# GpSimd stage that splits the probabilities into three bf16 parts: copies replaced by two-input multiplies with a constant tile

A Trainium2 kernel in raw Bass, reviewed for correctness before it was run.

## The reference

~~~python
import numpy as np
import jax
import jax.numpy as jnp
def _softmax(x, axis=-1):
    return jax.nn.softmax(x, axis=axis)
def _gelu(x):
    return jax.nn.gelu(x, approximate=True)
def _silu(x):
    return jax.nn.silu(x)
def _sigmoid(x):
    return jax.nn.sigmoid(x)
def _layernorm(x, axis=-1, eps=1e-05):
    m = jnp.mean(x, axis=axis, keepdims=True)
    v = jnp.var(x, axis=axis, keepdims=True)
    return (x - m) / jnp.sqrt(v + eps)
def _scatter_add(tgt, idx, src, axis=0):
    return tgt.at[idx].add(src)
def _segment_sum(src, seg, n):
    return jax.ops.segment_sum(src, seg, n)
kernel_name = 'mk_rec_standalone_d1_rec_r8_e1a572'
def setup_inputs(seed: int=0):
    np.random.seed(seed)
    _w = jnp.asarray
    def _rec_inputs():
        import jax
        import jax.numpy as jnp
        _rk = jax.random.key(seed)
        r_last_memory = -0.00493535 + 1.00056 * jax.random.normal(jax.random.fold_in(_rk, 1), (2048, 64), jnp.float32)
        r_all_memory = -0.000612844 + 1.00049 * jax.random.normal(jax.random.fold_in(_rk, 2), (2048, 50, 64), jnp.float32)
        r_seq_item = jnp.stack([jax.random.randint(jax.random.fold_in(jax.random.fold_in(_rk, 3), 0), (2048,), 41, 39933, jnp.int32), jax.random.randint(jax.random.fold_in(jax.random.fold_in(_rk, 3), 1), (2048,), 63, 4989, jnp.int32), jax.random.randint(jax.random.fold_in(jax.random.fold_in(_rk, 3), 2), (2048,), 38, 5000, jnp.int32), jax.random.randint(jax.random.fold_in(jax.random.fold_in(_rk, 3), 3), (2048,), 101, 39979, jnp.int32), jax.random.randint(jax.random.fold_in(jax.random.fold_in(_rk, 3), 4), (2048,), 89, 39994, jnp.int32), jax.random.randint(jax.random.fold_in(jax.random.fold_in(_rk, 3), 5), (2048,), 34, 39958, jnp.int32), jax.random.randint(jax.random.fold_in(jax.random.fold_in(_rk, 3), 6), (2048,), 40, 39975, jnp.int32), jax.random.randint(jax.random.fold_in(jax.random.fold_in(_rk, 3), 7), (2048,), 42, 39988, jnp.int32), jax.random.randint(jax.random.fold_in(jax.random.fold_in(_rk, 3), 8), (2048,), 2, 39974, jnp.int32), jax.random.randint(jax.random.fold_in(jax.random.fold_in(_rk, 3), 9), (2048,), 49, 39949, jnp.int32), jax.random.randint(jax.random.fold_in(jax.random.fold_in(_rk, 3), 10), (2048,), 59, 39959, jnp.int32), jax.random.randint(jax.random.fold_in(jax.random.fold_in(_rk, 3), 11), (2048,), 16, 39997, jnp.int32), jax.random.randint(jax.random.fold_in(jax.random.fold_in(_rk, 3), 12), (2048,), 110, 4987, jnp.int32), jax.random.randint(jax.random.fold_in(jax.random.fold_in(_rk, 3), 13), (2048,), 72, 39966, jnp.int32), jax.random.randint(jax.random.fold_in(jax.random.fold_in(_rk, 3), 14), (2048,), 112, 39977, jnp.int32), jax.random.randint(jax.random.fold_in(jax.random.fold_in(_rk, 3), 15), (2048,), 59, 39987, jnp.int32), jax.random.randint(jax.random.fold_in(jax.random.fold_in(_rk, 3), 16), (2048,), 62, 39918, jnp.int32), jax.random.randint(jax.random.fold_in(jax.random.fold_in(_rk, 3), 17), (2048,), 17, 39863, jnp.int32), jax.random.randint(jax.random.fold_in(jax.random.fold_in(_rk, 3), 18), (2048,), 9, 39975, jnp.int32), jax.random.randint(jax.random.fold_in(jax.random.fold_in(_rk, 3), 19), (2048,), 7, 39923, jnp.int32), jax.random.randint(jax.random.fold_in(jax.random.fold_in(_rk, 3), 20), (2048,), 20, 39948, jnp.int32), jax.random.randint(jax.random.fold_in(jax.random.fold_in(_rk, 3), 21), (2048,), 30, 39988, jnp.int32), jax.random.randint(jax.random.fold_in(jax.random.fold_in(_rk, 3), 22), (2048,), 17, 39972, jnp.int32), jax.random.randint(jax.random.fold_in(jax.random.fold_in(_rk, 3), 23), (2048,), 19, 4997, jnp.int32), jax.random.randint(jax.random.fold_in(jax.random.fold_in(_rk, 3), 24), (2048,), 55, 5000, jnp.int32), jax.random.randint(jax.random.fold_in(jax.random.fold_in(_rk, 3), 25), (2048,), 78, 39998, jnp.int32), jax.random.randint(jax.random.fold_in(jax.random.fold_in(_rk, 3), 26), (2048,), 32, 39967, jnp.int32), jax.random.randint(jax.random.fold_in(jax.random.fold_in(_rk, 3), 27), (2048,), 8, 39993, jnp.int32), jax.random.randint(jax.random.fold_in(jax.random.fold_in(_rk, 3), 28), (2048,), 100, 39935, jnp.int32), jax.random.randint(jax.random.fold_in(jax.random.fold_in(_rk, 3), 29), (2048,), 40, 39939, jnp.int32), jax.random.randint(jax.random.fold_in(jax.random.fold_in(_rk, 3), 30), (2048,), 32, 39969, jnp.int32), jax.random.randint(jax.random.fold_in(jax.random.fold_in(_rk, 3), 31), (2048,), 9, 4999, jnp.int32), jax.random.randint(jax.random.fold_in(jax.random.fold_in(_rk, 3), 32), (2048,), 3, 39989, jnp.int32), jax.random.randint(jax.random.fold_in(jax.random.fold_in(_rk, 3), 33), (2048,), 17, 39997, jnp.int32), jax.random.randint(jax.random.fold_in(jax.random.fold_in(_rk, 3), 34), (2048,), 35, 39953, jnp.int32), jax.random.randint(jax.random.fold_in(jax.random.fold_in(_rk, 3), 35), (2048,), 47, 39995, jnp.int32), jax.random.randint(jax.random.fold_in(jax.random.fold_in(_rk, 3), 36), (2048,), 11, 39967, jnp.int32), jax.random.randint(jax.random.fold_in(jax.random.fold_in(_rk, 3), 37), (2048,), 20, 39918, jnp.int32), jax.random.randint(jax.random.fold_in(jax.random.fold_in(_rk, 3), 38), (2048,), 112, 39986, jnp.int32), jax.random.randint(jax.random.fold_in(jax.random.fold_in(_rk, 3), 39), (2048,), 6, 39937, jnp.int32), jax.random.randint(jax.random.fold_in(jax.random.fold_in(_rk, 3), 40), (2048,), 116, 4996, jnp.int32), jax.random.randint(jax.random.fold_in(jax.random.fold_in(_rk, 3), 41), (2048,), 3, 39965, jnp.int32), jax.random.randint(jax.random.fold_in(jax.random.fold_in(_rk, 3), 42), (2048,), 5, 39958, jnp.int32), jax.random.randint(jax.random.fold_in(jax.random.fold_in(_rk, 3), 43), (2048,), 20, 39979, jnp.int32), jax.random.randint(jax.random.fold_in(jax.random.fold_in(_rk, 3), 44), (2048,), 55, 39988, jnp.int32), jax.random.randint(jax.random.fold_in(jax.random.fold_in(_rk, 3), 45), (2048,), 50, 39974, jnp.int32), jax.random.randint(jax.random.fold_in(jax.random.fold_in(_rk, 3), 46), (2048,), 1, 39990, jnp.int32), jax.random.randint(jax.random.fold_in(jax.random.fold_in(_rk, 3), 47), (2048,), 65, 39994, jnp.int32), jax.random.randint(jax.random.fold_in(jax.random.fold_in(_rk, 3), 48), (2048,), 2, 39934, jnp.int32), jax.random.randint(jax.random.fold_in(jax.random.fold_in(_rk, 3), 49), (2048,), 8, 39935, jnp.int32)], axis=1)
        return (r_last_memory, r_all_memory, r_seq_item)
    r_last_memory, r_all_memory, r_seq_item = _rec_inputs()
    def _L0_rec_setup():
        import jax, jax.numpy as jnp
        import numpy as np
        HIDDEN = 64
        SEQ_LEN = 50
        NUM_ITEM = 5000
        BATCH = 1024
        key = jax.random.key(seed)
        ks = jax.random.split(key, 8)
        all_memory = jax.random.normal(ks[0], (BATCH, SEQ_LEN, HIDDEN), dtype=jnp.float32)
        last_memory = jax.random.normal(ks[1], (BATCH, HIDDEN), dtype=jnp.float32)
        seq_item = jax.random.randint(ks[2], (BATCH, SEQ_LEN), 0, NUM_ITEM)
        s = 1.0 / np.sqrt(HIDDEN)
        Wr = jax.random.normal(ks[3], (HIDDEN, HIDDEN), dtype=jnp.float32) * s
        Ur = jax.random.normal(ks[4], (HIDDEN, HIDDEN), dtype=jnp.float32) * s
        Vr_w = jax.random.normal(ks[5], (HIDDEN,), dtype=jnp.float32) * s
        Vr_b = jnp.zeros((), dtype=jnp.float32)
        return {'all_memory': all_memory, 'last_memory': last_memory, 'seq_item': seq_item, 'Wr': Wr, 'Ur': Ur, 'Vr_w': Vr_w, 'Vr_b': Vr_b}
    _L0_rec_all = _L0_rec_setup()
    _L0_rec_in = {k: v for k, v in _L0_rec_all.items() if k in ('Wr', 'Ur', 'Vr_w', 'Vr_b')}
    del _L0_rec_all
    return {'r_last_memory': r_last_memory, 'r_all_memory': r_all_memory, 'r_seq_item': r_seq_item, 'L0_rec_Wr': _L0_rec_in['Wr'], 'L0_rec_Ur': _L0_rec_in['Ur'], 'L0_rec_Vr_w': _L0_rec_in['Vr_w'], 'L0_rec_Vr_b': _L0_rec_in['Vr_b']}
def reference(r_last_memory, r_all_memory, r_seq_item, L0_rec_Wr, L0_rec_Ur, L0_rec_Vr_w, L0_rec_Vr_b):
    import jax
    import jax.numpy as jnp
    def _L0_rec_ref(all_memory, last_memory, seq_item, Wr, Ur, Vr_w, Vr_b):
        import jax, jax.numpy as jnp
        import numpy as np
        HIDDEN = 64
        SEQ_LEN = 50
        NUM_ITEM = 5000
        BATCH = 1024
        a = jnp.einsum('bsh,kh->bsk', all_memory, Ur)
        l = jnp.einsum('bh,kh->bk', last_memory, Wr)
        h = jnp.tanh(a + l[:, None, :])
        scores = jnp.einsum('bsh,h->bs', h, Vr_w) + Vr_b
        probs = jax.nn.softmax(scores, axis=-1)
        B = probs.shape[0]
        out = jnp.zeros((B, NUM_ITEM), dtype=probs.dtype)
        out = out.at[jnp.arange(B)[:, None], seq_item].add(probs)
        return out
    y = _L0_rec_ref(r_all_memory, r_last_memory, r_seq_item, L0_rec_Wr, L0_rec_Ur, L0_rec_Vr_w, L0_rec_Vr_b)
    return y
_drawn_inputs = setup_inputs
def setup_inputs(seed=0):
    import zlib
    import numpy as np
    out = dict(_drawn_inputs(seed))
    spreads = {}
    factors = {}
    for name, (base, spread) in spreads.items():
        noise = np.random.default_rng([zlib.crc32(name.encode()), seed]).standard_normal(out[name].shape)
        drawn = base * np.exp(spread * noise) if base else spread * noise
        out[name] = jnp.asarray(drawn.astype(out[name].dtype))
    for name, factor in factors.items():
        out[name] = (out[name] * factor).astype(out[name].dtype)
    return out
~~~

## The kernel before

This version passed the check below.

~~~python
from contextlib import ExitStack
import concourse.bass as bass
from concourse import mybir
F32 = mybir.dt.float32
BF16 = mybir.dt.bfloat16
I32 = mybir.dt.int32
ALU = mybir.AluOpType
ACT = mybir.ActivationFunctionType
AX = mybir.AxisListType
BATCH, SEQ, HID, ITEMS = 2048, 50, 64, 5000
P = 128
PAIR = 2 * SEQ
SUPERS = BATCH // (2 * P)
CHUNKS = PAIR // 2
GROUPS = -(-CHUNKS // 4)
RUN = 128
MAJORS = ITEMS // RUN
TAIL = ITEMS - MAJORS * RUN
WIDTH = RUN + TAIL
ROWS = 2 * MAJORS
PARTS = 3
BATCH_PAIRS = 8
SLOTS = P // BATCH_PAIRS
UNITS = (3, 3, 2)
NU = len(UNITS)
AB = 4
STAGES = 4
HEAD = 9
HEAD_SLOT = SLOTS - HEAD
X_PIECES = ((0, 4), (4, 8), (8, GROUPS))
STORES = 3
def chunks_of(g):
    return range(4 * g, min(4 * g + 4, CHUNKS))
def group_at(j, slot, lag):
    at = slot - lag
    if -HEAD <= at < GROUPS - HEAD:
        s, g = j + 1, at + HEAD
    elif at >= HEAD_SLOT:
        s, g = j + 2, at - HEAD_SLOT
    else:
        return None
    if isinstance(j, int) and not 0 <= s < SUPERS:
        return None
    return s, g
def number(s, g):
    return GROUPS * s + g
def freed(s, g):
    return number(s, g) - (1 if g else 0)
def wait(eng, sem, value):
    if not isinstance(value, int) or value > 0:
        eng.wait_ge(sem, value)
def steps(eng, last, body):
    with eng.Fori(0, last) as j:
        body(j)
    for j in range(last, SUPERS):
        body(j)
def build(nc, last_memory, all_memory, seq_item, Wr, Ur, Vr_w, Vr_b, out):
    x_dram = all_memory.rearrange("(t p r) s h -> t p (r s h)", p=P, r=2)
    last_dram = last_memory.rearrange("(t p r) h -> p t (r h)", p=P, r=2)
    item_dram = seq_item.rearrange("(t p r) s -> p t (r s)", p=P, r=2)
    out_rows = out.rearrange("(t i g r) n -> t i r g n", i=SLOTS, g=BATCH_PAIRS, r=2)
    with ExitStack() as ctx:
        def sb(name, shape, dt=F32):
            return ctx.enter_context(nc.sbuf_tensor(name, shape, dt))
        def bank(name):
            return ctx.enter_context(nc.psum_tensor(name, [P, 512], F32))
        def sem(name):
            return ctx.enter_context(nc.semaphore(name))
        ident = sb("ident", [P, P])
        w_nat = sb("w_nat", [P, 3, P])
        w_t = sb("w_t", [P, 3, P])
        v_col = sb("v_col", [P, 1])
        v_w = sb("v_w", [P, 4, 32])
        vb_col = sb("vb_col", [P, 1])
        iota_a = sb("iota_a", [P, ROWS], BF16)
        iota_b = sb("iota_b", [P, WIDTH], BF16)
        last_nat = sb("last_nat", [P, SUPERS, P])
        last_t = sb("last_t", [P, SUPERS, P])
        lt = sb("lt", [P, 2, SUPERS, P])
        item = sb("item", [P, SUPERS, PAIR], I32)
        it_f = sb("it_f", [P, SUPERS, PAIR])
        it_neg = sb("it_neg", [P, SUPERS, PAIR])
        it_code = sb("it_code", [P, SUPERS, PAIR])
        it_minor = sb("it_minor", [P, SUPERS, PAIR])
        codes_t = sb("codes_t", [PAIR, SUPERS, 2, P], BF16)
        x = sb("x", [P, PAIR * HID])
        xt = sb("xt", [P, 2, 512])
        z = sb("z", [P, 2, 512])
        h = sb("h", [P, 2, 512])
        s_sb = sb("s_sb", [P, 512])
        sc = sb("sc", [P, PAIR])
        sc_max = sb("sc_max", [P, 2])
        sc_sub = sb("sc_sub", [P, PAIR])
        e = sb("e", [P, PAIR])
        e_sum = sb("e_sum", [P, 2])
        e_inv = sb("e_inv", [P, 2])
        prob = sb("prob", [P, PAIR])
        prob_t = sb("prob_t", [PAIR, P])
        rest1 = sb("rest1", [PAIR, P])
        rest2 = sb("rest2", [PAIR, P])
        parts = sb("parts", [PAIR, PARTS, P], BF16)
        parts2 = sb("parts2", [PAIR, P, PARTS, 2], BF16)
        codes2 = sb("codes2", [PAIR, 2, P, 2], BF16)
        oh = sb("oh", [PAIR, 2, BATCH_PAIRS, ROWS], BF16)
        a_w = [sb(f"a_w{i}", [PAIR, BATCH_PAIRS, PARTS, ROWS], BF16) for i in range(AB)]
        b_w = [sb(f"b_w{i}", [PAIR, BATCH_PAIRS, WIDTH], BF16) for i in range(AB)]
        stage = [sb(f"stage{i}", [ROWS, BATCH_PAIRS, WIDTH]) for i in range(STAGES)]
        xt_ps = bank("xt_ps")
        a_ps = [bank(f"a_ps{i}") for i in range(2)]
        s_ps = bank("s_ps")
        misc_ps = bank("misc_ps")
        out_ps = [bank(f"out_ps{i}") for i in range(NU)]
        zeroed = sem("zeroed")
        consts = sem("consts")
        w_loaded = sem("w_loaded")
        small_loaded = sem("small_loaded")
        last_loaded = sem("last_loaded")
        item_loaded = sem("item_loaded")
        v_ready = sem("v_ready")
        setup_ps = sem("setup_ps")
        setup_sb = sem("setup_sb")
        item_step = sem("item_step")
        codes_ps = sem("codes_ps")
        codes_sb = sem("codes_sb")
        x_loaded = [sem(f"x_loaded{i}") for i in range(len(X_PIECES))]
        xt_full = sem("xt_full")
        xt_ready = sem("xt_ready")
        a_full = sem("a_full")
        z_ready = sem("z_ready")
        h_ready = sem("h_ready")
        h_used = sem("h_used")
        s_ready = sem("s_ready")
        st_full = sem("st_full")
        softmax_step = sem("softmax_step")
        e_ready = sem("e_ready")
        pt_full = sem("pt_full")
        pt_ready = sem("pt_ready")
        part_step = sem("part_step")
        spread = sem("spread")
        oh_ready = sem("oh_ready")
        ab_ready = sem("ab_ready")
        out_full = sem("out_full")
        out_ready = sem("out_ready")
        stored = [sem(f"stored{i}") for i in range(STAGES)]
        block = ctx.enter_context(nc.Block())
        @block.sync
        def _(sp):
            def load_x(s, piece):
                g0, g1 = X_PIECES[piece]
                lo, hi = 4 * g0 * P, min(4 * g1, CHUNKS) * P
                sp.dma_start(x[:, lo:hi], x_dram[s, :, lo:hi]).then_inc(x_loaded[piece], 16)
            def reload_x(s, piece):
                if isinstance(s, int) and s >= SUPERS:
                    return
                sp.wait_ge(xt_full, number(s - 1, X_PIECES[piece][1]))
                load_x(s, piece)
            def body(j, scatter=True):
                for slot in range(SLOTS):
                    if slot == 4:
                        reload_x(j + 2, 2)
                    if scatter:
                        buf = slot % STAGES
                        sp.wait_ge(out_ready, NU + NU * (SLOTS * j + slot + 1))
                        for r in range(2):
                            rows = out_rows[j, slot, r, :, 0:MAJORS * RUN].rearrange("g (m c) -> m g c", c=RUN)
                            sp.dma_start(rows, stage[buf][MAJORS * r:MAJORS * (r + 1), :, 0:RUN])\
                              .then_inc(stored[buf], 16)
                        sp.dma_start(out_rows[j, slot, :, :, MAJORS * RUN:ITEMS],
                                     stage[buf][MAJORS - 1:ROWS:MAJORS, :, RUN:WIDTH]).then_inc(stored[buf], 16)
                    if slot == HEAD_SLOT + 4:
                        reload_x(j + 3, 0)
                    if slot == HEAD_SLOT + 8:
                        reload_x(j + 3, 1)
            for piece in range(len(X_PIECES)):
                load_x(0, piece)
            reload_x(1, 0)
            reload_x(1, 1)
            body(-1, scatter=False)
            steps(sp, SUPERS - 3, body)
            for buf in range(STAGES):
                sp.wait_ge(stored[buf], 16 * STORES * SUPERS * (SLOTS // STAGES))
        @block.gpsimd
        def _(pool):
            pool.memset(w_nat[:, :, :], 0.0)
            pool.memset(v_w[:, :, :], 0.0).then_inc(zeroed, 1)
            pool.memset(ident[:, :], 0.0).then_inc(consts, 1)
            pool.wait_ge(consts, 1)
            pool.affine_select(out=ident[:, :], in_=ident[:, :], compare_op=ALU.not_equal, fill=1.0, base=0,
                               pattern=[[-1, P]], channel_multiplier=1).then_inc(consts, 1)
            pool.iota(iota_a[:, :], pattern=[[1, ROWS]], base=0, channel_multiplier=0,
                      allow_small_or_imprecise_dtypes=True)
            pool.iota(iota_b[:, :], pattern=[[1, WIDTH]], base=0, channel_multiplier=0,
                      allow_small_or_imprecise_dtypes=True).then_inc(consts, 1)
            def body(j):
                s = j + 1
                if isinstance(s, int) and s >= SUPERS:
                    return
                pool.wait_ge(pt_ready, s + 1)
                wait(pool, spread, 2 * s)
                pool.tensor_copy(parts[:, 0, :], prob_t[:, :]).then_inc(part_step, 1)
                pool.wait_ge(part_step, 5 * s + 1)
                pool.tensor_tensor(rest1[:, :], prob_t[:, :], parts[:, 0, :], ALU.subtract).then_inc(part_step, 1)
                pool.wait_ge(part_step, 5 * s + 2)
                pool.tensor_copy(parts[:, 1, :], rest1[:, :]).then_inc(part_step, 1)
                pool.wait_ge(part_step, 5 * s + 3)
                pool.tensor_tensor(rest2[:, :], rest1[:, :], parts[:, 1, :], ALU.subtract).then_inc(part_step, 1)
                pool.wait_ge(part_step, 5 * s + 4)
                pool.tensor_copy(parts[:, 2, :], rest2[:, :]).then_inc(part_step, 1)
            body(-1)
            steps(pool, SUPERS - 1, body)
        @block.scalar
        def _(act):
            act.wait_ge(zeroed, 1)
            for r in range(2):
                half = slice(HID * r, HID * (r + 1))
                act.dma_start(w_nat[half, 0, half], Ur).then_inc(w_loaded, 16)
                for item_of_block in range(2):
                    act.dma_start(w_nat[HID * item_of_block:HID * (item_of_block + 1), 1 + r, half], Wr)\
                       .then_inc(w_loaded, 16)
            act.dma_start(last_nat[:, :, :], last_dram).then_inc(last_loaded, 16)
            for r in range(2):
                act.dma_start(v_col[HID * r:HID * (r + 1), :], Vr_w.rearrange("(h a) -> h a", a=1))\
                   .then_inc(small_loaded, 16)
            act.dma_start(vb_col[:, :], Vr_b.rearrange("(b a) -> b a", a=1).to_broadcast((P, 1)))\
               .then_inc(small_loaded, 16)
            act.dma_start(item[:, :, :], item_dram).then_inc(item_loaded, 16)
            act.wait_ge(setup_ps, 1)
            act.activation(w_t[:, :, :], misc_ps[:, 0:3 * P], ACT.Copy).then_inc(setup_sb, 1)
            for half in range(2):
                act.wait_ge(setup_ps, 2 + half)
                act.activation(last_t[:, 4 * half:4 * half + 4, :], a_ps[half][:, :], ACT.Copy).then_inc(setup_sb, 1)
            for k in range(4):
                r, half = k // 2, k % 2
                act.wait_ge(setup_ps, 4 + k)
                act.activation(lt[:, r, 4 * half:4 * half + 4, :], out_ps[k % NU][:, :], ACT.Copy)\
                   .then_inc(setup_sb, 1)
            def body(j, scatter=True, slots=range(SLOTS)):
                s = j + 1
                chain = not isinstance(s, int) or 0 <= s < SUPERS
                for slot in slots:
                    if (at := group_at(j, slot, 0)) is not None:
                        g, n = at[1], len(chunks_of(at[1])) * P
                        act.wait_ge(xt_full, number(*at) + 1)
                        wait(act, a_full, freed(*at))
                        act.activation(xt[:, g % 2, 0:n], xt_ps[:, 0:n], ACT.Copy).then_inc(xt_ready, 1)
                    if chain and slot == 7:
                        act.wait_ge(h_used, number(s, GROUPS))
                        wait(act, st_full, s)
                        act.activation(s_sb[:, :], s_ps[:, :], ACT.Identity, bias=vb_col[:, 0:1]).then_inc(s_ready, 1)
                    if chain and slot == 10:
                        act.wait_ge(softmax_step, 6 * s + 3)
                        act.activation(e[:, :], sc_sub[:, :], ACT.Exp).then_inc(e_ready, 1)
                    if chain and slot == 12:
                        act.wait_ge(pt_full, s + 1)
                        wait(act, part_step, 5 * s)
                        act.activation(prob_t[:, :], misc_ps[0:PAIR, 0:P], ACT.Copy).then_inc(pt_ready, 1)
                    if scatter:
                        buf, at_pair = slot % STAGES, 0
                        act.wait_ge(stored[buf], 16 * STORES * ((SLOTS // STAGES) * j + slot // STAGES))
                        for u, n in enumerate(UNITS):
                            act.wait_ge(out_full, NU * AB + NU * (SLOTS * j + slot) + u + 1)
                            act.activation(stage[buf][:, at_pair:at_pair + n, :], out_ps[u][0:ROWS, 0:n * WIDTH],
                                           ACT.Copy).then_inc(out_ready, 1)
                            at_pair += n
                    if (at := group_at(j, slot, 2)) is not None:
                        g, n = at[1], len(chunks_of(at[1])) * P
                        act.wait_ge(z_ready, number(*at) + 1)
                        wait(act, h_used, freed(*at))
                        act.activation(h[:, g % 2, 0:n], z[:, g % 2, 0:n], ACT.Tanh).then_inc(h_ready, 1)
            body(-2, scatter=False, slots=range(HEAD_SLOT, SLOTS))
            for t in range(SUPERS):
                act.wait_ge(codes_ps, t + 1)
                act.activation(codes_t[:, t, :, :], out_ps[t % NU][0:PAIR, 0:2 * P], ACT.Copy).then_inc(codes_sb, 1)
            act.sem_inc(out_ready, NU)
            body(-1, scatter=False)
            steps(act, SUPERS - 2, body)
        @block.vector
        def _(dve):
            def item_math():
                done = [0]
                def link(ins):
                    done[0] += 1
                    ins.then_inc(item_step, 1)
                    return done[0]
                dve.wait_ge(item_loaded, 16)
                link(dve.tensor_copy(it_f[:, :, :], item[:, :, :]))
                yield
                dve.wait_ge(item_step, done[0])
                link(dve.tensor_scalar(it_neg[:, :, :], it_f[:, :, :], 0.0, float(ITEMS), ALU.is_lt, ALU.mult))
                yield
                dve.wait_ge(item_step, done[0])
                link(dve.tensor_tensor(it_f[:, :, :], it_f[:, :, :], it_neg[:, :, :], ALU.add))
                yield
                dve.wait_ge(item_step, done[0])
                link(dve.tensor_scalar(it_f[:, :, :], it_f[:, :, :], -1.0, float(ITEMS), ALU.max, ALU.min))
                yield
                dve.wait_ge(item_step, done[0])
                link(dve.tensor_scalar(it_neg[:, :, :], it_f[:, :, :], 1.0 / RUN, -(RUN - 1) / (2.0 * RUN),
                                       ALU.mult, ALU.add))
                yield
                dve.wait_ge(item_step, done[0])
                link(dve.tensor_scalar(it_neg[:, :, :], it_neg[:, :, :], ROUND, None, ALU.add))
                yield
                dve.wait_ge(item_step, done[0])
                link(dve.tensor_scalar(it_neg[:, :, :], it_neg[:, :, :], -ROUND, 0.0, ALU.add, ALU.max))
                yield
                dve.wait_ge(item_step, done[0])
                link(dve.tensor_scalar(it_neg[:, :, :], it_neg[:, :, :], float(MAJORS - 1), None, ALU.min))
                yield
                dve.wait_ge(item_step, done[0])
                flat = "p t q -> p (t q)"
                link(dve.scalar_tensor_tensor(it_minor[:, :, :].rearrange(flat), it_neg[:, :, :].rearrange(flat),
                                              -float(RUN), it_f[:, :, :].rearrange(flat), ALU.mult, ALU.add))
                dve.tensor_copy(it_code[:, :, 0:SEQ], it_neg[:, :, 0:SEQ])
                link(dve.tensor_scalar(it_code[:, :, SEQ:PAIR], it_neg[:, :, SEQ:PAIR], float(MAJORS), None,
                                       ALU.add))
                assert done[0] == ITEM_STEPS
                yield
            def add_last(s, g):
                cs = chunks_of(g)
                dve.wait_ge(a_full, number(s, g) + 1)
                wait(dve, h_ready, freed(s, g))
                for r in range(2):
                    own = [c for c in cs if c // (CHUNKS // 2) == r]
                    if not own:
                        continue
                    lo, n = own[0] - cs[0], len(own)
                    view = lambda ap: ap[:, lo * P:(lo + n) * P].rearrange("p (c q) -> p c q", q=P)
                    ins = dve.tensor_tensor(view(z[:, g % 2, :]), view(a_ps[g % 2]),
                                            lt[:, r, s, :].unsqueeze(1).to_broadcast((P, n, P)), ALU.add)
                ins.then_inc(z_ready, 1)
            def softmax_head(s):
                dve.wait_ge(st_full, s + 1)
                wait(dve, softmax_step, 6 * s)
                for t in range(4):
                    for_j = 4 if t < 3 else 1
                    for_c = 4 if t < 3 else 2
                    src = misc_ps[:, :].rearrange("p (c j m) -> p j c m", c=4, j=4)
                    dst = sc[:, 32 * t:32 * t + 8 * for_j if t < 3 else PAIR]
                    ins = dve.tensor_copy(dst.rearrange("p (j c m) -> p j c m", j=for_j, c=for_c),
                                          src[:, 0:for_j, 0:for_c, 2 * t:2 * t + 2])
                ins.then_inc(softmax_step, 1)
                by_row = lambda ap: ap[:, :].rearrange("p (r s) -> p r s", r=2)
                dve.wait_ge(softmax_step, 6 * s + 1)
                dve.tensor_reduce(sc_max[:, :], by_row(sc), AX.X, ALU.max).then_inc(softmax_step, 1)
                dve.wait_ge(softmax_step, 6 * s + 2)
                dve.tensor_tensor(by_row(sc_sub), by_row(sc), sc_max[:, :].unsqueeze(2).to_broadcast((P, 2, SEQ)),
                                  ALU.subtract).then_inc(softmax_step, 1)
            def softmax_tail(s):
                by_row = lambda ap: ap[:, :].rearrange("p (r s) -> p r s", r=2)
                dve.wait_ge(e_ready, s + 1)
                dve.tensor_reduce(e_sum[:, :], by_row(e), AX.X, ALU.add).then_inc(softmax_step, 1)
                dve.wait_ge(softmax_step, 6 * s + 4)
                dve.reciprocal(e_inv[:, :], e_sum[:, :]).then_inc(softmax_step, 1)
                dve.wait_ge(softmax_step, 6 * s + 5)
                wait(dve, pt_full, s)
                dve.tensor_tensor(by_row(prob), by_row(e), e_inv[:, :].unsqueeze(2).to_broadcast((P, 2, SEQ)),
                                  ALU.mult).then_inc(softmax_step, 1)
            def spread_parts(j):
                dve.wait_ge(part_step, 5 * (j + 1))
                wait_own(ab_ready, SLOTS * j)
                dve.tensor_copy(parts2[:, :, :, :],
                                parts[:, :, :].rearrange("k c q -> k q c").unsqueeze(3)
                                .to_broadcast((PAIR, P, PARTS, 2))).then_inc(spread, 1)
                dve.tensor_copy(codes2[:, :, :, :],
                                codes_t[:, j, :, :].unsqueeze(3).to_broadcast((PAIR, 2, P, 2))).then_inc(spread, 1)
                dve.wait_ge(spread, 2 * (j + 1))
            def wait_own(own, value):
                dve.wait_ge(own, value)
            def make_ab(j, i):
                n = SLOTS * j + i
                pairs = slice(BATCH_PAIRS * i, BATCH_PAIRS * (i + 1))
                kg = (PAIR, BATCH_PAIRS)
                dve.wait_ge(out_full, NU * (n + 1))
                two = "k (m a) -> k m a"
                ia = iota_a[0:PAIR, :].rearrange(two, a=2).unsqueeze(1).to_broadcast((*kg, ROWS // 2, 2))
                code = codes2[:, 0, pairs, :].unsqueeze(2).to_broadcast((*kg, ROWS // 2, 2))
                dve.tensor_tensor(oh[:, i % 2, :, :].rearrange("k g (m a) -> k g m a", a=2), ia, code,
                                  ALU.is_equal).then_inc(oh_ready, 1)
                ib = iota_b[0:PAIR, :].rearrange(two, a=2).unsqueeze(1).to_broadcast((*kg, WIDTH // 2, 2))
                minor = codes2[:, 1, pairs, :].unsqueeze(2).to_broadcast((*kg, WIDTH // 2, 2))
                dve.tensor_tensor(b_w[i % AB][:, :, :].rearrange("k g (m a) -> k g m a", a=2), ib, minor,
                                  ALU.is_equal)
                dve.wait_ge(oh_ready, n + 1)
                shape = (*kg, PARTS, ROWS // 2, 2)
                plain = oh[:, i % 2, :, :].rearrange("k g (m a) -> k g m a", a=2).unsqueeze(2).to_broadcast(shape)
                weight = parts2[:, pairs, :, :].unsqueeze(3).to_broadcast(shape)
                dve.tensor_tensor(a_w[i % AB][:, :, :, :].rearrange("k g c (m a) -> k g c m a", a=2), plain, weight,
                                  ALU.mult).then_inc(ab_ready, 1)
            def body(j, scatter=True, slots=range(SLOTS), between=None):
                s = j + 1
                chain = not isinstance(s, int) or 0 <= s < SUPERS
                if scatter:
                    spread_parts(j)
                for slot in slots:
                    if scatter:
                        make_ab(j, slot)
                    if (at := group_at(j, slot, 2)) is not None:
                        add_last(*at)
                    if between is not None:
                        next(between, None)
                    if chain and slot == 9:
                        softmax_head(s)
                    if chain and slot == 11:
                        softmax_tail(s)
            dve.wait_ge(zeroed, 1)
            dve.wait_ge(small_loaded, 48)
            for t in range(4):
                for half in range(2):
                    rows = slice(HID * half, HID * (half + 1))
                    ins = dve.tensor_copy(v_w[rows, t, 2 * t + half:2 * t + half + 1], v_col[rows, 0:1])
            ins.then_inc(v_ready, 1)
            dve.wait_ge(setup_sb, 7)
            math = item_math()
            body(-2, scatter=False, slots=range(HEAD_SLOT, SLOTS), between=math)
            for _ in math:
                pass
            body(-1, scatter=False)
            dve.wait_ge(consts, 3)
            dve.wait_ge(codes_sb, SUPERS)
            steps(dve, SUPERS - 2, body)
        @block.tensor
        def _(pe):
            def transpose(dst, src):
                return pe.transpose(dst, src, ident[0:src.shape[0], 0:src.shape[0]])
            def body(j, scatter=True, slots=range(SLOTS)):
                s = j + 1
                chain = not isinstance(s, int) or 0 <= s < SUPERS
                for slot in slots:
                    if (at := group_at(j, slot, 3)) is not None:
                        g, n = at[1], len(chunks_of(at[1])) * P
                        pe.wait_ge(h_ready, number(*at) + 1)
                        if g == 0:
                            wait(pe, s_ready, at[0])
                        strip = slice(32 * (g % 4), 32 * (g % 4) + 32)
                        pe.matmul(s_ps[strip, 0:n], v_w[:, g // 4, :], h[:, g % 2, 0:n], start=g < 4,
                                  stop=g + 4 >= GROUPS, skip_group_check=True).then_inc(h_used, 1)
                    if (at := group_at(j, slot, 0)) is not None:
                        g = at[1]
                        for piece, (g0, _) in enumerate(X_PIECES):
                            if g == g0:
                                pe.wait_ge(x_loaded[piece], 16 * (at[0] + 1))
                        wait(pe, xt_ready, number(*at))
                        for k, c in enumerate(chunks_of(g)):
                            ins = transpose(xt_ps[:, k * P:(k + 1) * P], x[:, c * P:(c + 1) * P])
                        ins.then_inc(xt_full, 1)
                    if scatter:
                        buf, pair = slot % AB, 0
                        pe.wait_ge(ab_ready, SLOTS * j + slot + 1)
                        for u, n in enumerate(UNITS):
                            pe.wait_ge(out_ready, NU * (SLOTS * j + slot) + u + 1)
                            for q in range(n):
                                for part in range(PARTS):
                                    ins = pe.matmul(out_ps[u][0:ROWS, q * WIDTH:(q + 1) * WIDTH],
                                                    a_w[buf][:, pair, part, :], b_w[buf][:, pair, :],
                                                    start=part == 0, stop=part == PARTS - 1)
                                pair += 1
                            ins.then_inc(out_full, 1)
                    if (at := group_at(j, slot, 0)) is not None:
                        g, n = at[1], len(chunks_of(at[1])) * P
                        pe.wait_ge(xt_ready, number(*at) + 1)
                        wait(pe, z_ready, freed(*at))
                        pe.matmul(a_ps[g % 2][:, 0:n], w_t[:, 0, :], xt[:, g % 2, 0:n], start=True, stop=True)\
                          .then_inc(a_full, 1)
                    if chain and slot == 8:
                        pe.wait_ge(s_ready, s + 1)
                        wait(pe, pt_ready, s)
                        for c in range(4):
                            ins = transpose(misc_ps[:, c * P:(c + 1) * P], s_sb[:, c * P:(c + 1) * P])
                        ins.then_inc(st_full, 1)
                    if chain and slot == 11:
                        pe.wait_ge(softmax_step, 6 * s + 6)
                        transpose(misc_ps[0:PAIR, 0:P], prob[:, :]).then_inc(pt_full, 1)
            pe.wait_ge(consts, 2)
            pe.wait_ge(w_loaded, 6 * 16)
            for k in range(3):
                ins = transpose(misc_ps[:, k * P:(k + 1) * P], w_nat[:, k, :])
            ins.then_inc(setup_ps, 1)
            pe.wait_ge(last_loaded, 16)
            for half in range(2):
                for k in range(4):
                    ins = transpose(a_ps[half][:, k * P:(k + 1) * P], last_nat[:, 4 * half + k, :])
                ins.then_inc(setup_ps, 1)
            for k in range(4):
                r, half = k // 2, k % 2
                pe.wait_ge(setup_sb, 2 + half)
                if k >= NU:
                    pe.wait_ge(setup_sb, 4 + k - NU)
                pe.matmul(out_ps[k % NU][:, :], w_t[:, 1 + r, :], last_t[:, 4 * half:4 * half + 4, :],
                          start=True, stop=True).then_inc(setup_ps, 1)
            pe.wait_ge(v_ready, 1)
            pe.sem_inc(out_full, NU * AB)
            body(-2, scatter=False, slots=range(HEAD_SLOT, SLOTS))
            pe.wait_ge(item_step, ITEM_STEPS)
            pe.wait_ge(setup_sb, 7)
            for t in range(SUPERS):
                if t >= NU:
                    pe.wait_ge(codes_sb, t - NU + 1)
                transpose(out_ps[t % NU][0:PAIR, 0:P], it_code[:, t, :])
                transpose(out_ps[t % NU][0:PAIR, P:2 * P], it_minor[:, t, :]).then_inc(codes_ps, 1)
            body(-1, scatter=False)
            pe.wait_ge(codes_sb, SUPERS)
            steps(pe, SUPERS - 2, body)
ROUND = 1.5 * 2.0 ** 23
ITEM_STEPS = 10
def kernel(**inputs):
    import numpy as np
    import concourse.bacc as bacc
    from concourse.bass_utils import run_bass_kernel_spmd
    nc = bacc.Bacc("TRN2", target_bir_lowering=False, num_devices=1)
    names = ["r_last_memory", "r_all_memory", "r_seq_item", "L0_rec_Wr", "L0_rec_Ur", "L0_rec_Vr_w", "L0_rec_Vr_b"]
    arrays, args = {}, []
    for name in names:
        a = np.ascontiguousarray(inputs[name])
        if a.ndim == 0:
            a = a.reshape(1)
        arrays[name] = a
        args.append(nc.dram_tensor(name, a.shape, mybir.dt.from_np(a.dtype), kind="ExternalInput").ap())
    out = nc.dram_tensor("out", (BATCH, ITEMS), F32, kind="ExternalOutput").ap()
    build(nc, *args, out)
    r = run_bass_kernel_spmd(nc, [arrays], core_ids=[0])
    return r.results[0]["out"]
~~~

## The change

The kernel splits each transposed fp32 probability tile into three bf16 parts on GpSimd, so that bf16 one-hot matmuls can rebuild full precision in PSUM. This version does the three rounding steps as `tensor_tensor` multiplies by a tile of ones instead of `tensor_copy`, so every step of the split uses the same instruction. The tile `ones` is filled once during GpSimd's constant setup and reused on every trip.

~~~diff
--- before.py
+++ after.py
@@ -97,8 +97,9 @@
         prob = sb("prob", [P, PAIR])
         prob_t = sb("prob_t", [PAIR, P])
         rest1 = sb("rest1", [PAIR, P])
         rest2 = sb("rest2", [PAIR, P])
+        ones = sb("ones", [PAIR, P])
         parts = sb("parts", [PAIR, PARTS, P], BF16)
         parts2 = sb("parts2", [PAIR, P, PARTS, 2], BF16)
         codes2 = sb("codes2", [PAIR, 2, P, 2], BF16)
         oh = sb("oh", [PAIR, 2, BATCH_PAIRS, ROWS], BF16)
@@ -186,8 +187,9 @@
             pool.memset(ident[:, :], 0.0).then_inc(consts, 1)
             pool.wait_ge(consts, 1)
             pool.affine_select(out=ident[:, :], in_=ident[:, :], compare_op=ALU.not_equal, fill=1.0, base=0,
                                pattern=[[-1, P]], channel_multiplier=1).then_inc(consts, 1)
+            pool.memset(ones[:, :], 1.0)
             pool.iota(iota_a[:, :], pattern=[[1, ROWS]], base=0, channel_multiplier=0,
                       allow_small_or_imprecise_dtypes=True)
             pool.iota(iota_b[:, :], pattern=[[1, WIDTH]], base=0, channel_multiplier=0,
                       allow_small_or_imprecise_dtypes=True).then_inc(consts, 1)
@@ -196,17 +198,17 @@
                 if isinstance(s, int) and s >= SUPERS:
                     return
                 pool.wait_ge(pt_ready, s + 1)
                 wait(pool, spread, 2 * s)
-                pool.tensor_copy(parts[:, 0, :], prob_t[:, :]).then_inc(part_step, 1)
+                pool.tensor_tensor(parts[:, 0, :], prob_t[:, :], ones[:, :], ALU.mult).then_inc(part_step, 1)
                 pool.wait_ge(part_step, 5 * s + 1)
                 pool.tensor_tensor(rest1[:, :], prob_t[:, :], parts[:, 0, :], ALU.subtract).then_inc(part_step, 1)
                 pool.wait_ge(part_step, 5 * s + 2)
-                pool.tensor_copy(parts[:, 1, :], rest1[:, :]).then_inc(part_step, 1)
+                pool.tensor_tensor(parts[:, 1, :], rest1[:, :], ones[:, :], ALU.mult).then_inc(part_step, 1)
                 pool.wait_ge(part_step, 5 * s + 3)
                 pool.tensor_tensor(rest2[:, :], rest1[:, :], parts[:, 1, :], ALU.subtract).then_inc(part_step, 1)
                 pool.wait_ge(part_step, 5 * s + 4)
-                pool.tensor_copy(parts[:, 2, :], rest2[:, :]).then_inc(part_step, 1)
+                pool.tensor_tensor(parts[:, 2, :], rest2[:, :], ones[:, :], ALU.mult).then_inc(part_step, 1)
             body(-1)
             steps(pool, SUPERS - 1, body)
         @block.scalar
         def _(act):
~~~

## The check

The check is the build for the chip, then a run in the instruction-level simulator with its race detector on. The run must end, and the outputs must be finite and agree with the reference within bounds. The ways it can end:

A. it passes
B. a data race: two accesses to the same memory (SBUF, PSUM or DRAM) that nothing orders, a PSUM bank conflict among them
C. a semaphore race: a wait that different increments can meet, or an increment or clear that is not ordered with a wait and can change what the wait sees
D. deadlock or hang: instructions wait on each other for ever, whether the build finds the cycle, the simulator stops, or the run times out
E. NaN or inf turns up in an output or on the way
F. wrong values: finite, but they differ from the reference by more than the check allows
G. a read of memory that was never written or still holds another tile's data, or an access out of bounds
H. the build refuses the kernel: no space, an operand or instruction that the hardware rules do not allow, or a check of the builder such as low-precision accumulation
I. the chip stops the program with an error

## The review, before the run

**New buffer `ones`, the main risk.** The only writer is `pool.memset(ones[:, :], 1.0)`, which carries no increment of its own. The readers are the three multiplies in the GpSimd `body`. Writer and reader share an engine, so the question is whether a semaphore orders them.

The next increment after the memset on this engine is the one on `iota_b`, which takes `consts` to 3. Completion there would cover the memset, as the `zeroed` increment on `v_w` already covers `w_nat`. But GpSimd never waits for `consts` 3. Its only `consts` wait is `pool.wait_ge(consts, 1)`, before the new memset.

**First trip, s = 0.** Two waits precede the first multiply:
- `pool.wait_ge(pt_ready, s + 1)` waits for 1.
- `wait(pool, spread, 2 * s)` has value 0, so the helper emits nothing.

Tracing `pt_ready` = 1 backwards: ACT's copy to `prob_t` follows `pt_full`. That comes from PE's transpose after `softmax_step` 6, which DVE raises in `softmax_tail(0)` inside `body(-1)`.
- PE has waited `consts` >= 2, which is `affine_select`, issued before the memset of `ones`.
- DVE's `dve.wait_ge(consts, 3)` stands after `body(-1, scatter=False)`, so it is not an ancestor of `softmax_tail(0)`.
- ACT has waited `zeroed`, also earlier.

No path runs from the completion of `memset(ones)` to the first multiply. Only program order and elapsed time separate them.

**Does program order count?** The passing version never relies on it for a GpSimd, DVE or ACT dependency:
- `pool.wait_ge(consts, 1)` stands between the memset of `ident` and `affine_select`.
- `part_step` is waited between every two steps of the split.
- DVE waits on its own `item_step`, `oh_ready` and `spread`.
- DVE also waits for same-engine reuse: `wait_own(ab_ready, SLOTS * j)` and `wait(dve, softmax_step, 6 * s)`.

The Trainium skill's GPSIMD Engine Reference says consecutive Pool instructions are not a barrier between cores, and that completion gates only what waits on the semaphore. Each core would read its own partitions of `ones` here, so the silicon would probably return 1.0. A detector that demands a completion wait would still report the pair.

**Later reads.** The second multiply waits for `part_step` 5s+1. That increment comes from the first multiply, issued after the memset, so in-order completion covers `ones` from there on. Trips with s >= 1 are covered too. The exposed read is the first one.

**Counts.** Each replaced instruction keeps its `.then_inc(part_step, 1)`. There are still five per trip, matching 5s+1 to 5s+4 and DVE's `5 * (j + 1)`. `consts` still ends at 3. No wait has changed, so no new deadlock.

**Other buffers.** `parts`, `rest1`, `rest2` and `prob_t` keep their readers, writers and waits. `parts` is rewritten only after `spread` 2s. ACT rewrites `prob_t` after `part_step` 5s.

**Shapes and space.** `ones` is [100, 128] fp32 and matches `prob_t` and `rest1`. It adds 512 bytes per partition to roughly 135 KiB. Everything is in SBUF, so GpSimd may touch it. An fp32 multiply with bf16 output is not a new kind of operand mix, because the existing subtract already mixes fp32 and bf16.

**Numerics.** Multiplying by 1.0 and rounding to bf16 gives what the copy gave. The residual chain is unchanged. The values stay finite, and `ones` is written over all 100 partitions before simulated execution reaches the read.

**Port contention.** A two-input GpSimd instruction is slower than a copy, which costs time and not correctness.

The least trusted place is the first multiply of `body(-1)` reading `ones`. A `pool.wait_ge(consts, 3)` before `body(-1)` would close it.

Chances: A 16%, B 78%, C 1%, D 1%, E 0.5%, F 0.5%, G 1%, H 1.5%, I 0.5%.

Forecast: B

## The result

The version failed with a data race.

~~~text
RaceCondition: Single-core race (core 0)
READ(ones) without proper synchronization with prior op WRITE(ones) which is Pool instruction #10, but this READ is only synchronized with Pool instructions through #9.
Prior Instruction I-669 :  PL Memset out=[dt.float32@ones_set:[[128, 100], [1, 128]]] mode=Const constant=1065353216 
Current Instruction I-673 :  PL TensorTensor wait:S[pt_ready]>=1 out=[dt.bfloat16@parts_set:[[384, 100], [1, 128]]] in=[dt.float32@prob_t_set:[[128, 100], [1, 128]], dt.float32@ones_set:[[128, 100], [1, 128]]] op=AluOpType.mult  update:S[part_step]++1
~~~

## The repair

A later version passed the same check. Against the failing version:

~~~diff
--- before.py
+++ after.py
@@ -208,6 +208,7 @@
                 pool.tensor_tensor(rest2[:, :], rest1[:, :], parts[:, 1, :], ALU.subtract).then_inc(part_step, 1)
                 pool.wait_ge(part_step, 5 * s + 4)
                 pool.tensor_tensor(parts[:, 2, :], rest2[:, :], ones[:, :], ALU.mult).then_inc(part_step, 1)
+            pool.wait_ge(consts, 3)
             body(-1)
             steps(pool, SUPERS - 1, body)
         @block.scalar
~~~

## Why

**The fault.** The change adds a GpSimd constant and reads it on the same engine with no semaphore between the two:

- writer: `pool.memset(ones[:, :], 1.0)`, with no increment of its own;
- first reader: `pool.tensor_tensor(parts[:, 0, :], prob_t[:, :], ones[:, :], ALU.mult)` in `body(-1)`, where s = 0.

As this code stands, the memset's completion can be learned before the first multiply only through a later Pool increment. The first one after it is on the `iota_b` instruction, which takes `consts` to 3. Nothing ahead of the first multiply waits for that value:

- Pool's only `consts` wait is `pool.wait_ge(consts, 1)`, above the memset.
- At s = 0, `wait(pool, spread, 2 * s)` has value 0 and emits nothing.
- That leaves `pool.wait_ge(pt_ready, s + 1)`. The tool prints it as the read's only wait, `wait:S[pt_ready]>=1`, which also places the read in the s = 0 trip.

**What `pt_ready` carries.** ACT's copy into `prob_t` follows `pt_full`, which PE raises after DVE's softmax. PE began with `pe.wait_ge(consts, 2)`, the `affine_select` increment. DVE's `dve.wait_ge(consts, 3)` stands after its own `body(-1, scatter=False)`, so it is no ancestor of that softmax. The best ordering that reaches the read is therefore through `affine_select`.

This is what the message says. The memset is Pool instruction #10, and the read is "only synchronized with Pool instructions through #9". `affine_select` stands directly before the memset in the code, so it is #9 if nothing else is counted between them. Program order on Pool alone, with no wait on a later increment, earned no credit from the detector.

**Why the old version was clean.** `tensor_copy` read only `prob_t` or the residuals, each covered by a wait. GpSimd read none of its late constants. DVE reads the two iota tiles only after it has waited for `consts` 3.

**The repair.** One line, `pool.wait_ge(consts, 3)`, stands before `body(-1)`. The `iota_b` increment follows the memset in Pool's order, and the run shows that the detector takes this as covering the memset. Because the wait precedes the first trip, it covers every read of `ones` in `body(-1)` and in the loop from `steps(pool, SUPERS - 1, body)`. It cannot block for ever: Pool itself issues all three `consts` increments earlier in its own stream.

It cures the missing order; it does not hide the access from the check. The repair contains nothing else, so the arithmetic of the multiplies, the five `part_step` increments and the tile's shape had no part in the fault.

**What is not settled.** The tool printed one finding, so the failing run does not show how the second and third multiplies would be judged without the added wait. They follow waits on `part_step`, whose first increment comes from a Pool instruction later than the memset, so they look covered; not run. An increment on the memset itself that Pool waits for before the first multiply, with the later `consts` values adjusted, should also serve; not run.

## On a chip

Harm is unlikely: the GPSIMD Engine Reference warns of reads from partitions that a different core wrote, while here each core would read back its own partitions of `ones`, and only after the whole softmax chain behind `pt_ready`. That rests on the skill page and the code; no chip run is shown, and the simulator run shows only that the detector objects.

## The review in hindsight

The forecast was right, and the race was the one named: the first multiply of `body(-1)` reading `ones`. The deciding step was tracing `pt_ready` back through each engine's `consts` waits. It found PE at 2, ACT only at `zeroed`, and DVE's wait for 3 standing after `body(-1, scatter=False)`. The tool's "only synchronized with Pool instructions through #9" fits that trace.

The second useful step was to see that `wait(pool, spread, 2 * s)` emits nothing at s = 0, so the read has a single wait. The third was to ask whether program order counts, and to answer from the waits the passing version already placed between dependent instructions on one engine.

The proposed `pool.wait_ge(consts, 3)` before `body(-1)` is the repair that passed. Two small slips do not bear on the forecast: it is the first subtract that waits for `part_step` 5s+1, while the second multiply follows it and waits for 5s+2; and the SBUF tensors declared before the change sum to about 128 KiB per partition, not 135. The remark that later reads are covered is consistent with the runs but was not tested apart from the added wait.

## What to carry to other kernels

When a change gives an engine a new constant to read, find the increment that reports the constant's write and the wait ahead of the first read that needs that increment; being on the same engine did not count as order here. A wait on another engine's semaphore helps only if its chain passes through that increment or a later one from the writing engine, so trace the chain back to the exact value each engine waited for. Check the first trip by itself, since waits whose value is zero there may not be emitted at all.
